# A change to a kernel

A Trainium2 kernel in raw Bass. Each change is traced through the code before it is run; then its result is given, and at the end why.

## The inputs

From the reference program:

~~~python
kernel_name = 'mk_perceiver_d2_seqx_r4_950e23'
~~~

The reference program's inputs, by name, type and shape:

~~~text
x: float32 [8, 64, 512]
ctx_512: float32 [8, 1601, 128]
L0_xattn_Wq: float32 [512, 512]
L0_xattn_Wkv_expand: float32 [1024, 128]
L0_xattn_Wout: float32 [512, 512]
L0_attn_w_qkv: float32 [512, 1536]
L0_attn_w_proj: float32 [512, 512]
L0_ffn_Wg: float32 [2, 512, 8]
L0_ffn_bg: float32 [2, 8]
L0_ffn_Wup: float32 [6, 512, 256]
L0_ffn_bup: float32 [6, 256]
L0_ffn_Wsw: float32 [6, 256, 256]
L0_ffn_bsw: float32 [6, 256]
L0_ffn_Wdn: float32 [6, 256, 512]
L0_ffn_bdn: float32 [6, 512]
L0_ffn_Wsu: float32 [512, 512]
L0_ffn_bsu: float32 [512]
L0_ffn_Wsa: float32 [256, 256]
L0_ffn_bsa: float32 [256]
L0_ffn_Wsd: float32 [512, 512]
L0_ffn_bsd: float32 [512]
L1_xattn_Wq: float32 [2048, 512]
L1_xattn_w_kc_q: float32 [16, 128, 384]
L1_xattn_w_kc_kv: float32 [16, 128, 128]
L1_xattn_W_qr: float32 [16, 384, 64]
L1_xattn_W_kr: float32 [16, 128, 64]
L1_xattn_Wo: float32 [512, 2048]
L1_attn_W_in: float32 [4384, 512]
L1_attn_conv_w: float32 [2304, 4]
L1_attn_conv_b: float32 [2304]
L1_attn_dt_bias: float32 [32]
L1_attn_A_log: float32 [32]
L1_attn_D_param: float32 [32]
L1_attn_norm_w: float32 [2048]
L1_attn_W_out: float32 [512, 2048]
L1_ffn_gate_w: float32 [512, 8]
L1_ffn_Wg: float32 [8, 512, 256]
L1_ffn_Wu: float32 [8, 512, 256]
L1_ffn_Wd: float32 [8, 256, 512]
L1_ffn_A: float32 [8, 512, 16]
L1_ffn_B: float32 [8, 16, 512]
~~~

## The kernel

This version passes the check below. Parts that the changes do not touch are left out, as marked.

~~~python
from contextlib import ExitStack
import numpy as np
import concourse.bass as bass
from concourse import mybir
F32 = mybir.dt.float32
F32R = mybir.dt.float32r
BF16 = mybir.dt.bfloat16
ALU = mybir.AluOpType
ACT = mybir.ActivationFunctionType
AX_X = mybir.AxisListType.X
P = 128
B, S, H = 8, 64, 512
T = B * S
FT = H // P
G = T // P
CTX, CD = 1601, 128
# ... lines 17 to 23 left out
QT = XQ // P
ROTARY_HEADS = 14
KT = 13
# ... lines 27 to 35 left out
    half = CHUNK // 2
# ... lines 37 to 63 left out
    pair = np.arange(XQ // 2)
# ... lines 65 to 70 left out
def shape_constants():
# ... lines 72 to 96 left out
    tiles = lambda a: a.reshape(QT, P, S).transpose(1, 0, 2)
    own = query_order()
    by_source = np.concatenate([own[P:2 * P], own[:P], own[2 * P:]])
    put("cos_q", tiles(np.cos(fq)[own]))
    put("sin_q", tiles((np.sin(fq) * sign_q)[by_source]))
# ... lines 102 to 113 left out
def lay_out(i):
# ... lines 115 to 117 left out
    def chunk(*tiles):
        chunks.append(np.concatenate(tiles, axis=1))
# ... lines 120 to 134 left out
    def up_c(e, tiles=(0, 1)):
        w, o = (i["L0_ffn_Wup"][e], 0) if e < GATED else (i["L0_ffn_Wsu"], 2 * (e - GATED))
        for m in tiles:
# ... lines 138 to 230 left out
    tiles = np.concatenate([ctx, np.zeros((B, KT * P - CTX, CD), np.float32)], axis=1)
    return {
        "x": np.ascontiguousarray(i["x"].reshape(T, FT, P).transpose(2, 1, 0)),
        "ctx_first": np.ascontiguousarray(ctx[:, :S].reshape(T, CD).T),
        "ctx": np.ascontiguousarray(tiles.reshape(B, KT, P, CD).transpose(0, 2, 1, 3)),
# ... lines 236 to 238 left out
def perceiver_stack(nc, x_in, ctx_first, ctx_in, weights, small_in, constants_in, rope_k_in, rotary_in_dram, x_out):
    starts = plan_starts()
    last_stage = LAST_STAGE
    with ExitStack() as held:
        def sb(name, shape, dt=F32, scope=None):
            return (scope or held).enter_context(nc.sbuf_tensor(name, shape, dt))
        def sem(name):
            return held.enter_context(nc.semaphore(name))
# ... lines 247 to 256 left out
        psum = held.enter_context(nc.psum_tensor("psum", [P, 8, 512], F32))
# ... lines 258 to 273 left out
        xc = sb("xc", [P, FT, T], F32, ln_scope)
        sq = sb("sq", [P, FT, T], F32, ln_scope)
# ... lines 276 to 300 left out
            pairs_p = psum[:, 5, :].rearrange("p (a g e j) -> p a g e j", a=2, g=G, e=NE)
            gate_col = sb("gate_col", [P, 4, G, 1], F32, scope)
            w_rows = sb("w_rows", [W_ROWS, T], F32R, scope)
            w_split = sb("w_split", [P, G, W_ROWS], F32R, scope)
            bias_r = sb("bias_r", [W_ROWS, H], F32R, scope)
            select_r = sb("select_r", [32 + NE, NE * P], F32R, scope)
            select_lora_r = sb("select_lora_r", [32 + NE, P], F32R, scope)
            hid = sb("hid", [P, 2, 2, T], F32, scope)
            hid_pair = sb("hid_pair", [P, 2, 2, T], F32R, scope)
            act_o = sb("act_o", [P, 2, T], F32, scope)
            mid = sb("mid", [P, 2, T], F32, scope)
            mid_pairs = sb("mid_pairs", [P, 2, 2, 2, T], F32R, scope)
            mid_pair = mid_pairs[:, 0, :, :, :]
            lora_h = sb("lora_h", [P, T], F32, scope)
            lora_w = sb("lora_w", [P, T], F32, scope)
            lora_pair = sb("lora_pair", [P, 2, T], F32R, scope)
            logit_rows = lora_w[0:NE, :]
        with ExitStack() as scope:
            hk_pair = sb("hk_pair", [P, 2, 2, T], F32R, scope)
            by_sin, shift, rotary_q = xc, xc[:, QT, :], rstd
            turned = sb("turned", [P, 2, QT, T], F32, scope)
            rotary_w = sb("rotary_w", [P, ROTARY_HEADS, QT * XR + P], F32, scope)
        with ExitStack() as scope:
            conv_acc = sb("conv_acc", [P, 2, T], F32, scope)
            bc_t = sb("bc_t", [P, 2, T], F32, scope)
            dt_s = sb("dt_s", [P, 5, G * MH], F32, scope)
            exp_a = sb("exp_a", [P, MH], F32, scope)
            g_mask = sb("g_mask", [P, G, S], F32, scope)
            xs_t = sb("xs_t", [P, 2, 2, T], F32, scope)
            silu_g = sb("silu_g", [P, 2, 2, T], F32, scope)
            decay_in = sb("decay_in", [P, 2, 2, G, 4, S], F32R, scope)
            a_pair = sb("a_pair", [P, 2, G * MH], F32R, scope)
            after_r = sb("after_r", [P, P], F32R, scope)
            mix = sb("mix", [P, G, 4, S], F32, scope)
            xdt = sb("xdt", [P, G, 4, MP], F32, scope)
            y_sum = sb("y_sum", [P, 2, T], F32, scope)
            y_sq = sb("y_sq", [P, 2, T], F32, scope)
            sq_sum = sb("sq_sum", [P, T], F32, scope)
            gated_pair = decay_in[:, :, :, :, :, :].rearrange("p b a g h t -> p (b a g h t)").rearrange(
                "p (k a t) -> p k a t", k=4, a=2)
        with ExitStack() as scope:
            ctx_pair, lat_pair = (xn[:, half, :, :].rearrange("p (b a) t -> p b a t", b=2) for half in range(2))
        ln_scope.close()
        with ExitStack() as scope:
            kv_t = sb("kv_t", [P, 2, 2, CTX + 1], F32R, scope)
            expo = sb("expo", [P, 2, 2, CTX + 1], F32, scope)
            expo_t = sb("expo_t", [P, 4, 2, 512], F32R, scope)
            out_c = sb("out_c", [P, 256], F32, scope)
            sb("clear_of_rotary_w", [P, 4, 320], F32, scope)
            q_pair = sb("q_pair", [P, 2, 2, 256], F32R, scope)
            part_max = sb("part_max", [P, 2, 4], F32, scope)
            neg_m = sb("neg_m", [P, 2], F32, scope)
            part_sum = sb("part_sum", [P, 2, 2, 3], F32, scope)
            sums = sb("sums", [P, 2, 2], F32, scope)
            kv_pair = sb("kv_pair", [P, 2, 2, KT, CD], F32R, scope)
            rope_k = sb("rope_k", [P, 2, KT, CD], F32, scope)
            kv = sb("kv", [P, KT, CD], F32, scope)
            kv_turn = sb("kv_turn", [P, KT, CD], F32, scope)
            first_keys_raw = kv_turn[:, :, :].rearrange("p k d -> p (k d)")
        inputs_in, mean_set = sem("inputs_in"), sem("mean_set")
        pair_in, x_paired = [sem("pair_in_0"), sem("pair_in_1")], sem("x_paired")
        first_values = sem("first_values")
        smalls_in = sem("smalls_in")
        chunk_in = [sem("chunk_in_0"), sem("chunk_in_1")]
        quarter_in = [sem("quarter_in_0"), sem("quarter_in_1"), sem("quarter_in_2"), sem("quarter_in_3")]
        chunk_high = sem("chunk_high")
        chunk_split = sem("chunk_split")
        pool_started = sem("pool_started")
        chunk_used = sem("chunk_used")
        setup = sem("setup")
        x_ready, x_summed = sem("x_ready"), sem("x_summed")
# ... lines 372 to 378 stand in the diff
        qk_turned, rope_steps = sem("qk_turned"), sem("rope_steps")
        scores, maxed, shifted, expd = sem("scores"), sem("maxed"), sem("shifted"), sem("expd")
        prob_turned, prob_in = sem("prob_turned"), sem("prob_in")
        attended, heads_high, heads_low = sem("attended"), sem("heads_high"), sem("heads_low")
        out_done = sem("out_done")
        logits, logits_in = sem("logits"), sem("logits_in")
        gated, gate_exp = sem("gated"), sem("gate_exp")
        gate_step = sem("gate_step")
        rows_turned, rows_in = sem("rows_turned"), sem("rows_in")
        spread, spread_in = sem("spread"), sem("spread_in")
        first, second = sem("first"), sem("second")
        hid_high, hid_low = sem("hid_high"), sem("hid_low")
        silu_done, mid_step = sem("silu_done"), sem("mid_step")
        mid_high, mid_low = sem("mid_high"), sem("mid_low")
        lora_done, lora_in = sem("lora_done"), sem("lora_in")
        bias_set = sem("bias_set")
        mixed_out = sem("mixed_out")
        second_in, second_high, second_low = sem("second_in"), sem("second_high"), sem("second_low")
        x_kept = sem("x_kept")
        hk_high, hk_low = sem("hk_high"), sem("hk_low")
        rotary_loaded = [sem("rotary_loaded_0"), sem("rotary_loaded_1"), sem("rotary_loaded_2")]
        q_halves_moved, q_rotary, q_rotary_in = sem("q_halves_moved"), sem("q_rotary"), sem("q_rotary_in")
        q_done = sem("q_done")
        heads_summed, inv_log, inverse, heads_scaled = sem("heads_summed"), sem("inv_log"), sem("inverse"), sem("heads_scaled")
        q_big = sem("q_big")
        q_by_cos, q_by_sin, q_rotated = sem("q_by_cos"), sem("q_by_sin"), sem("q_rotated")
        q_lat, q_lat_in = sem("q_lat"), sem("q_lat_in")
        tables_in, ctx_loaded = sem("tables_in"), sem("ctx_loaded")
        kv_step, kv_half = sem("kv_step"), sem("kv_half")
        first_step = sem("first_step")
        values_high, values_split = sem("values_high"), sem("values_split")
        keys_t, keys_high, keys_low = sem("keys_t"), sem("keys_high"), sem("keys_low")
        qu_high, qu_low = sem("qu_high"), sem("qu_low")
        scored = sem("scored")
        max_part, max_done = sem("max_part"), sem("max_done")
        exp_done = sem("exp_done")
        summed, inverted = sem("summed"), sem("inverted")
        exp_t, exp_t_high, exp_t_low = sem("exp_t"), sem("exp_t_high"), sem("exp_t_low")
        context_sum, context_in = sem("context_sum"), sem("context_in")
        context_done = sem("context_done")
        ctx_high, ctx_low = sem("ctx_high"), sem("ctx_low")
        lat_done, lat_high, lat_low = sem("lat_done"), sem("lat_high"), sem("lat_low")
        d_out = sem("d_out")
        bc_done = sem("bc_done")
        conv_step, conv_silu = sem("conv_step"), sem("conv_silu")
        dt_done, dt_step, dt_exp, a_exp = sem("dt_done"), sem("dt_step"), sem("dt_exp"), sem("a_exp")
        g_done, g_masked = sem("g_done"), sem("g_masked")
        xs_done, gate_done, gate_silu = sem("xs_done"), sem("gate_done"), sem("gate_silu")
        decay_low = sem("decay_low")
        decay_ready, decay_sum, decay_exp, mixed = sem("decay_ready"), sem("decay_sum"), sem("decay_exp"), sem("mixed")
        xs_turned, xdt_ready, conv_last = sem("xs_turned"), sem("xdt_ready"), sem("conv_last")
        y_done, y_added, y_gated = sem("y_done"), sem("y_added"), sem("y_gated")
        y_squared, sq_added = sem("y_squared"), sem("sq_added")
        norm_sum, norm_log, norm_inv = sem("norm_sum"), sem("norm_log"), sem("norm_inv")
        gh_high, gh_low, gh_value = sem("gh_high"), sem("gh_low"), sem("gh_value")
        e_out, e_scaled = sem("e_out"), sem("e_scaled")
        block = held.enter_context(nc.Block())
        def chunk_regions():
            n = at = 0
            for stage, widths, reps in stream_plan():
                yield stage, n, at, widths, reps
                n += len(widths) * reps
                at += sum(widths) * P * reps
        def run_region(eng, region, step):
            _, n0, at0, widths, reps = region
            ats = [at0 + P * sum(widths[:j]) for j in range(len(widths))]
            if reps == 1:
                for j, w in enumerate(widths):
                    step(n0 + j, (n0 + j) // 2, ats[j], (n0 + j) % 2, w)
                return
# ... lines 449 to 538 left out
        def _(pool):
# ... lines 540 to 605 left out
            def first_context_steps():
                half = CD // 2
                pool.wait_ge(ctx_loaded, 16)
                for a, tiles in enumerate((slice(0, 7), slice(7, KT))):
                    cos, sin, at = rope_k[:, 0, tiles, :], rope_k[:, 1, tiles, :], 4 * a
                    pool.tensor_tensor(kv_turn[:, tiles, 0:half], kv[:, tiles, half:CD], sin[:, :, 0:half], ALU.mult)
                    pool.tensor_tensor(kv_turn[:, tiles, half:CD], kv[:, tiles, 0:half], sin[:, :, half:CD],
# ... lines 613 to 615 left out
                    pool.tensor_tensor(kv[:, tiles, :], kv[:, tiles, :], cos, ALU.mult).then_inc(first_step, 1)
                    yield
                    pool.wait_ge(first_step, at + 2)
                    pool.tensor_tensor(kv[:, tiles, :], kv[:, tiles, :], kv_turn[:, tiles, :], ALU.add
# ... lines 620 to 625 left out
                    ins = pool.tensor_scalar(kv_pair[:, 0, 0, tiles, :], kv[:, tiles, :], 1.0, 1.0, ALU.mult, ALU.mult)
# ... lines 627 to 629 left out
                    ins = pool.tensor_tensor(kv_pair[:, 0, 1, tiles, :], kv[:, tiles, :],
                                             kv_pair[:, 0, 0, tiles, :].bitcast(F32), ALU.subtract)
# ... lines 632 to 741 left out
            down = base + 5 * e + 8 if e < NE - 2 else base + 5 * NE - 4 + 2 * (e - NE + 2)
            return sw, down
        def query_chunk(h):
            return DB + 2 + 2 * h if h < XH - 1 else DB + 2 * XH - 1
        def turned_batch(i, k, last):
            return 2 * i + 1 if k < 3 else 2 * i + 2 if k in (4, 5, 6) and not last else None
        TURN_BANKS = (4, 5, 7)
        KEYS_BANK = 0
        FIRST_ROWS = {(0, 0): (1, 2, 0, 4), (0, 1): (5, 6, 7, 3)}
        def row_banks(unit, r):
            return FIRST_ROWS[unit, r] if isinstance(unit, int) and (unit, r) in FIRST_ROWS else (0, 1, 2, 3)
        def pair_bank(h):
            return 1 if h % 2 == 0 else 5
        def context_groups(k, last):
            order = [("exps", q) for q in range(3, 7)]
            if turned_batch(0, k, last) is not None:
                order = ([*order[:1], ("keys", 0), *order[1:]],
                         [*order[:1], ("keys", 1), order[1], ("keys", 2), *order[2:]],
                         [("keys", 3), *order])[k % 4]
            before = [("exps", q) for q in range(3)] + order
            return [(*g, TURN_BANKS[n % 3], before[n]) for n, g in enumerate(order)]
        def f_chunks(e):
            return (FB + 3 * e, FB + 3 * e + 1) if isinstance(e, int) and e < 2 else (FB + 3 * e + 1, FB + 3 * e + 2)
        def f_down(e):
            return FB + 3 * e + 6
        HALVES = (slice(0, T // 2), slice(T // 2, T))
        def conv_bank(v, m):
            return m if v else 4 + m
        def runs(stage):
            return STAGES.index(stage) <= STAGES.index(last_stage)
        @block.tensor
        def _(pe):
            def product(out, w, act, start=False, stop=False):
                pe.matmul(out, w(0), act(0), start=start, stop=False)
                pe.matmul(out, w(0), act(1), start=False, stop=False)
                return pe.matmul(out, w(1), act(0), start=False, stop=stop)
            def tokens(pair, k):
                return lambda part: pair[:, part, k, :]
            def tile_of(slot, t):
                return lambda part: weight(slot, part, t)
            def chunk_ready(n):
                pe.wait_ge(chunk_split, n + 1)
            def open_sums(tiles=range(FT)):
                for m in tiles:
                    pe.matmul(bank(4 + m), zero_b[:, 0:P], zero_b[:, :], start=True, stop=False)
            def keep_going(k_bank, products):
                for _ in range(products):
                    pe.matmul(bank(k_bank), zero_b[:, 0:P], zero_b[:, :], start=True, stop=True)
            def means(k, tiles):
                for f in tiles:
                    pe.wait_ge(x_ready, 4 * (k - 1) + f + 1)
                    mm = pe.matmul(bank(LN_BANKS[k][0]), mean_w[:, :], x[:, f, :], start=f == 0, stop=f == FT - 1)
                if f == FT - 1:
                    mm.then_inc(ln_mean, 1)
            def summed_means(k):
                summed = SUMMED[k]
                if summed == FT:
                    for half in range(2):
                        pe.wait_ge(x_summed, SUM_STEPS[k] - 1 + half)
                        pe.matmul(bank(LN_BANKS[k][2 * half])[:, HALVES[half]], mean_w[:, :], sq[:, 0, HALVES[half]],
                                  start=True, stop=True).then_inc(ln_mean, 1)
                    return
                pe.wait_ge(x_summed, SUM_STEPS[k])
                pe.matmul(bank(LN_BANKS[k][0]), mean_w[:, :], sq[:, 0, :], start=True, stop=False)
                for f in range(summed, FT):
                    pe.wait_ge(x_ready, 4 * (k - 1) + f - summed + 1)
                    mm = pe.matmul(bank(LN_BANKS[k][0]), mean_w[:, :], x[:, f, :], start=False, stop=f == FT - 1)
                mm.then_inc(ln_mean, 1)
            def first_means():
                for pair in range(2):
                    pe.wait_ge(x_paired, pair + 1)
# ... lines 813 to 822 stand in the diff
                if pair:
                    mm.then_inc(ln_var, 1)
            def layer_norm(k, first=0, meanwhile=None):
                if not k:
                    pe.wait_ge(mean_set, 1)
                    keep_going(LN_BANKS[k][1], 10)
                    first_means()
                elif k in SUMMED:
                    summed_means(k)
                else:
                    means(k, range(first, FT))
                for half in range(2):
                    if k and not half:
                        keep_going(LN_BANKS[k][1], 6)
                    for pair in range(2):
                        square_sums(k, half, pair)
                if meanwhile is not None:
                    meanwhile()
            def half_tokens(half, f):
                return lambda part: xn[:, part, f, HALVES[half]]
            def normal_tiles(k, tiles, later=()):
                for group, (half, first_f, end_f) in enumerate(NORMAL_GROUPS):
                    now = tiles if half else [*tiles, *later]
                    pe.wait_ge(ln_high, 5 * k + group + 1)
                    for out, weights_of, _ in now:
                        for f in range(first_f, end_f):
                            w, act = weights_of(f), half_tokens(half, f)
                            pe.matmul(out[:, HALVES[half]], w(0), act(0), start=f == 0, stop=False)
                            pe.matmul(out[:, HALVES[half]], w(1), act(0), start=False, stop=False)
                    pe.wait_ge(ln_low, 5 * k + group + 1)
                    for out, weights_of, signal in now:
                        for f in range(first_f, end_f):
                            mm = pe.matmul(out[:, HALVES[half]], weights_of(f)(0), half_tokens(half, f)(1),
                                           start=False, stop=f == FT - 1)
                        if half and end_f == FT:
                            mm.then_inc(signal, 1)
                for out, weights_of, signal in later:
                    for f in range(FT):
                        mm = product(out[:, HALVES[1]], weights_of(f), half_tokens(1, f), start=f == 0, stop=f == FT - 1)
                    mm.then_inc(signal, 1)
            def slot_tile(slot, first_tile):
                return lambda f: tile_of(slot, first_tile + f)
            def wide(slot, first_tile, act, out, kts=FT, close=True):
                for k in range(kts):
                    mm = product(out, tile_of(slot, first_tile + k), tokens(act, k),
                                 start=k == 0, stop=close and k == kts - 1)
                return mm
            def attention_scores(u, masked):
                if masked:
                    pe.wait_ge(q_in, u + 1)
                    pe.wait_ge(setup, 6)
                    pe.wait_ge(k_in, FT)
                else:
                    pe.wait_ge(rope_steps, 6 * (u - FT) + 6)
                    if u > FT:
                        pe.wait_ge(inv_log, u)
                if u:
                    pe.wait_ge(shifted, 2 * u)
                for h in range(HPT if masked else 0):
                    pe.matmul(bank(3 + h)[:, 0:4 * S], ident_b[:, :], mask_b[:, :, :].rearrange("p c k -> p (c k)"),
                              start=True, stop=False)
                for c in range(4):
                    for half in range(2):
                        tokens_b = slice((4 * half + c) * S, (4 * half + c + 1) * S)
                        for h in range(HPT):
                            rows = slice(h * HD, (h + 1) * HD)
                            mm = pe.matmul(bank(3 + h)[half * S:(half + 1) * S, c * S:(c + 1) * S], q_t[rows, tokens_b],
                                           k_t[rows, u if masked else 0, tokens_b], start=not masked,
                                           stop=not masked or c == 3)
                mm.then_inc(scores, 1)
            def attention_turns(u):
# ... lines 894 to 932 left out
            def out_products(n0, banks, units, tiles, heads):
                for k in heads:
                    pe.wait_ge(heads_low, 2 * (units - FT + k + 1))
                    for m in tiles:
# ... lines 937 to 1152 left out
            if runs("D"):
# ... lines 1154 to 1193 left out
                def rotary_queries(h, k_bank=4):
# ... lines 1195 to 1203 left out
                    for side in range(2):
                        mm = pe.matmul(bank(k_bank)[side * XR:(side + 1) * XR, HALVES[side]],
                                       rotary_w[:, slot, 2 * XR:3 * XR], turned[:, h % 2, 2, HALVES[side]],
# ... lines 1207 to 1367 left out
            if runs("E"):
# ... lines 1369 to 1373 left out
                for g in range(G):
                    for k in range(FT):
                        mm = pe.matmul(bank(2)[:, g * MH:(g + 1) * MH], xc[:, k, g * P:(g + 1) * P], dt_w[:, k, :],
# ... lines 1377 to 1468 left out
                    output_chunk(c)
                    if c == 6:
                        square_means()
            if runs("F"):
                layer_norm(5, 1)
                pe.wait_ge(setup, 10)
                chunk_ready(FB)
                normal_tiles(5, [(bank(4)[0:NE, :], gate_tile(2), logits), (bank(0), slot_tile(FB % 2, 0), first),
                                 (bank(1), slot_tile(FB % 2, FT), chunk_used)])
                chunk_ready(FB + 1)
                wide((FB + 1) % 2, 0, xn, bank(2)).then_inc(second, 1)
                turn_logits(2)
                wide((FB + 1) % 2, FT, xn, bank(3)).then_inc(chunk_used, 1)
                chunk_ready(FB + 2)
                wide(FB % 2, 0, xn, bank(7)).then_inc(chunk_used, 1)
                turn_rows(2)
                pe.wait_ge(silu_done, 2 * (2 * NE + 1))
                chunk_ready(FB + 3)
                wide((FB + 3) % 2, 0, xn, bank(0)).then_inc(first, 1)
                pe.wait_ge(rows_in, 3)
                pe.matmul(bank(4), select_lora_r[:, :], w_rows[0:32 + NE, :], start=True, stop=True
                          ).then_inc(lora_done, 1)
                pe.wait_ge(lora_in, 1)
                for e in range(3):
                    spread_row(e, F_SPREAD_BANKS[e])
                wide((FB + 3) % 2, FT, xn, bank(1)).then_inc(chunk_used, 1)
                for e in range(3, 6):
                    pe.wait_ge(spread_in, SPREAD_0[2] + e - 2)
                    spread_row(e, F_SPREAD_BANKS[e])
                pe.wait_ge(mid_step, 4 * 2 * NE + 2)
                chunk_ready(FB + 4)
                wide(FB % 2, 0, xn, bank(2)).then_inc(second, 1)
                for e in range(6, NE):
                    pe.wait_ge(spread_in, SPREAD_0[2] + e - 2)
                    spread_row(e, F_SPREAD_BANKS[e])
                wide(FB % 2, FT, xn, bank(3)).then_inc(chunk_used, 1)
                chunk_ready(FB + 5)
                pe.wait_ge(lora_in, 4)
                pe.wait_ge(spread_in, SPREAD_0[2] + NE)
                for m in range(FT):
                    mm = product(bank(4 + m), tile_of((FB + 5) % 2, m), lambda part: lora_pair[:, part, :], start=True)
                mm.then_inc(chunk_used, 1)
                down(FB + 6, FB % 2, 2 * NE)
                def expert_f(e, n, slot):
                    pe.wait_ge(silu_done, 2 * (2 * NE + e))
                    two_tiles(n, slot, xn, 0, first)
                    pe.wait_ge(mid_low, 2 * (2 * NE + e))
                    two_tiles(n + 1, 1 - slot, xn, 2, second)
                    down(n + 2, slot, 2 * NE + e - 1)
                for e in range(2, NE):
                    expert_f(e, FB + 3 * e + 1, (FB + 1 + e) % 2)
                down(FB + 25, (FB + 25) % 2, 3 * NE - 1, True)
        @block.scalar
        def _(act):
            def layer_norm(k, between=None):
                def squares(half, pair):
                    act.wait_ge(ln_centred, 4 * k + 2 * half + pair + 1)
                    act.activation(sq[:, 2 * pair:2 * pair + 2, HALVES[half]], xc[:, 2 * pair:2 * pair + 2, HALVES[half]],
                                   ACT.Square).then_inc(ln_squared, 1)
                def deviation(half):
                    cols = HALVES[half]
                    act.wait_ge(ln_var, 2 * k + half + 1)
                    act.activation(rstd[:, cols], bank(LN_BANKS[k][1 + half])[:, 0:T // 2], ACT.Ln, bias=eps[:, 0:1]
                                   ).then_inc(ln_log, 1)
                    act.wait_ge(ln_log, 2 * k + half + 1)
                    act.activation(rstd[:, cols], rstd[:, cols], ACT.Exp, scale=-0.5).then_inc(ln_rstd, 1)
                def high(group):
                    half, first, end = NORMAL_GROUPS[group]
                    act.wait_ge(ln_normal, 5 * k + group + 1)
                    act.copy(xn[:, 0, first:end, HALVES[half]], xc[:, first:end, HALVES[half]]).then_inc(ln_high, 1)
                if k:
# ... lines 1540 to 1548 stand in the diff
                deviation(1)
                for group in (2, 3, 4):
                    if between is not None:
                        between(group)
                    high(group)
            def queries_in(u, n):
                act.wait_ge(chunk_used, n + 1)
                act.mul(q_t[:, :], bank(0), HD ** -0.5).then_inc(q_in, 1)
            def values_in(stage, groups=range(G)):
                for g in groups:
                    act.wait_ge(v_done, G * stage + g + 1) if stage == 0 or g < G - 1 else act.wait_ge(chunk_used, BB + 3)
                    act.copy(v_tok[:, g, :], bank(3 * stage + g)).then_inc(v_in, 1)
            def attention_exps(u):
                for pair in range(2):
                    heads = prob[:, u % 2, 2 * pair:2 * pair + 2, :, :].rearrange("p h c k -> p (h c k)")
                    act.wait_ge(shifted, 2 * u + pair + 1)
                    act.activation(heads, heads, ACT.Exp, scale=1.0 if u < FT else HD ** -0.5).then_inc(expd, 1)
            def attention_turned_in(u):
                for pair in range(2):
                    act.wait_ge(prob_turned, 2 * u + pair + 1)
                    act.copy(prob_t[:, 2 * pair:2 * pair + 2, :, :].rearrange("p h j q -> p (h j q)"),
                             bank(attention_banks(u)[0][pair])).then_inc(prob_in, 1)
            def attention_inverse(u):
                first = attention_banks(u)[1][0]
                act.wait_ge(heads_summed, u + 1)
                if u:
                    act.wait_ge(heads_scaled, 2 * u)
                act.activation(inv[:, :, :], psum[:, first:first + 2, 0:2 * P], ACT.Ln).then_inc(inv_log, 1)
                act.wait_ge(inv_log, u + 1)
                act.activation(inv[:, :, :], inv[:, :, :], ACT.Exp, scale=-1.0).then_inc(inverse, 1)
            def attention_out(u):
                for odd in range(2):
                    act.wait_ge(heads_scaled, 2 * u + odd + 1)
                    act.copy(by_parity(heads_out[:, 0, u % FT, :], odd), by_parity(heads_f[:, u % 2, :], odd)
                             ).then_inc(heads_high, 1)
            act.preload_act_table_set("natural_log_exp_and_others")
            act.wait_ge(setup, 2)
            act.wait_ge(inputs_in, 16)
            act.copy(first_pair[:, 0, :], first_raw[:, :]).then_inc(setup, 1)
            layer_norm(0, lambda group: values_in(0, ((0,), (1, 2), (3,))[group - 2]))
            for m in range(FT // 2, FT):
                act.wait_ge(keys_done, m + 1) if m < FT - 1 else act.wait_ge(chunk_used, 1)
                act.copy(k_t[:, m, :], bank(4 + m)).then_inc(k_in, 1)
            queries_in(0, 1)
            queries_in(1, 2)
            attention_exps(0)
            for u in range(FT):
                attention_turned_in(u)
                if u < FT - 1:
                    attention_exps(u + 1)
                if u < FT - 2:
                    queries_in(u + 2, u + 3)
                attention_inverse(u)
                attention_out(u)
            if runs("B"):
                layer_norm(1)
                values_in(1)
                attention_exps(FT)
                for f in range(FT):
                    attention_turned_in(FT + f)
                    attention_inverse(FT + f)
                    attention_out(FT + f)
                    if f < FT - 1:
                        attention_exps(FT + f + 1)
            def spread_copies(p, experts, banks):
                for e in experts:
                    act.wait_ge(spread, SPREAD_0[p] + e + 1)
                    act.copy(wide_w[:, e, :], bank(banks[e])).then_inc(spread_in, 1)
            def logits_copy(p):
                act.wait_ge(logits, p + 1)
                act.copy(logit_rows, bank(4)[0:NE, :]).then_inc(logits_in, 1)
# ... lines 1620 to 1649 left out
            if runs("C"):
                layer_norm(2)
                for p in range(2):
# ... lines 1653 to 1668 left out
                    for m in range(FT if p == 0 else 0):
                        act.wait_ge(second_in, m + 1)
                        act.copy(xn[:, 0, m, :], sq[:, m, :]).then_inc(second_high, 1)
# ... lines 1672 to 1872 left out
                        act.activation(bank(6 + kk), gated_tile(tile), ACT.Copy,
                                       scale=small_at("norm_w")[:, tile:tile + 1]).then_inc(gh_value, 1)
                def gated_squares(c):
                    if c >= 2:
                        act.wait_ge(y_gated, IT)
                    for kk in range(2):
                        tile = 2 * c + kk
                        if tile >= 2:
                            act.wait_ge(sq_added, tile - 1)
                        out = bank(4 + kk) if c >= 2 else y_sq[:, kk, :]
                        act.activation(out, gated_tile(tile), ACT.Square).then_inc(y_squared, 1)
                for i in range(IT // 2):
                    inner_in(i)
                    if i:
                        decay_exps(i - 1)
                    if i == IT // 2 - 1:
                        gated_high(0)
                    gate_silus(i, 0)
                    inner_silus(i)
                    gate_silus(i, 1)
                decay_exps(IT // 2 - 1)
                gated_high(1)
                gated_squares(0)
                gated_high(2)
                gated_values(2)
                gated_squares(1)
                for c in range(3, 8):
                    gated_values(c)
                    gated_high(c)
                    if c < 7:
                        gated_squares(c - 1)
                    if c >= 6:
                        gated_squares(c)
                act.wait_ge(norm_sum, 1)
                act.activation(rstd[:, :], bank(4), ACT.Ln, bias=eps[:, 0:1], scale=H / INNER).then_inc(norm_log, 1)
                act.wait_ge(norm_log, 1)
                act.activation(rstd[:, :], rstd[:, :], ACT.Exp, scale=-0.5).then_inc(norm_inv, 1)
            if runs("F"):
                layer_norm(5)
                logits_copy(2)
                gate_exps(2)
                def silus_f(e):
                    for m in range(2):
                        act.wait_ge(first, e + 1) if m == 0 else act.wait_ge(chunk_used, f_chunks(e)[0] + 1)
                        act.activation(act_o[:, m, :], bank(m), ACT.Silu).then_inc(silu_done, 1)
                def middle_high_f(e):
                    if e >= 2:
                        act.wait_ge(chunk_used, f_down(e - 2) + 1)
                    for m in range(2):
                        act.wait_ge(mid_step, 4 * (2 * NE + e) + m + 3)
                        act.copy(mid_pairs[:, e % 2, 0, m, :], bank(2 + m)).then_inc(mid_high, 1)
                silus_f(0)
                act.wait_ge(chunk_used, FB + 3)
                act.copy(lora_h[:, :], bank(7)).then_inc(lora_in, 1)
                spread_copies(2, range(6), F_SPREAD_BANKS)
                act.wait_ge(mid_step, 4 * 2 * NE + 2)
                silus_f(1)
                spread_copies(2, range(6, NE), F_SPREAD_BANKS)
                middle_high_f(1)
                for e in range(2, NE):
                    act.wait_ge(mid_step, 4 * (2 * NE + e))
                    silus_f(e)
                    middle_high_f(e)
        @block.vector
        def _(dve):
            def low(out, value, high):
                return dve.tensor_tensor(out, value, high.bitcast(F32), ALU.subtract)
            def layer_norm(k, meanwhile=None):
                def centre(half):
                    k_bank = LN_BANKS[k][2 * half if k == 3 else 0]
                    mean = bank(k_bank)[:, HALVES[half]].unsqueeze(1).broadcast_to([P, 2, T // 2])
# ... lines 1944 to 1955 stand in the diff
                    dve.wait_ge(ln_rstd, 2 * k + half + 1)
                    tiles = xc[:, first:end, cols]
                    dve.tensor_tensor(tiles, tiles, rstd[:, cols].unsqueeze(1).broadcast_to([P, end - first, T // 2]),
                                      ALU.mult).then_inc(ln_normal, 1)
                def normal_low(group):
                    half, first, end = NORMAL_GROUPS[group]
                    dve.wait_ge(ln_high, 5 * k + group + 1)
                    low(xn[:, 1, first:end, HALVES[half]], xc[:, first:end, HALVES[half]],
                        xn[:, 0, first:end, HALVES[half]]).then_inc(ln_low, 1)
                if k == 3:
                    for half in range(2):
                        add_half_pair(1, half)
                        dve.wait_ge(ln_mean, MEANS_DONE[k] - 1 + half)
                        dve.wait_ge(x_ready, 4 * k - 1 + half)
                        centre(half)
                else:
                    dve.wait_ge(ln_mean, MEANS_DONE[k])
                    if k in SUMMED:
# ... lines 1974 to 1981 stand in the diff
                normalise(1)
                for group in range(5):
                    normal_low(group)
                    if group < 3:
                        normalise(group + 2)
            def add_tile(m, k):
                dve.tensor_tensor(x[:, m, :], x[:, m, :], bank(k), ALU.add).then_inc(x_ready, 1)
            def sum_tiles(k):
                at = SUM_FIRST[k]
                for m in range(1, SUMMED[k]):
                    if m > 1:
                        dve.wait_ge(x_summed, at + m - 1)
                    dve.tensor_tensor(sq[:, 0, :], x[:, 0, :] if m == 1 else sq[:, 0, :], x[:, m, :], ALU.add
                                      ).then_inc(x_summed, 1)
            def sum_output(k, m, k_bank):
                dve.wait_ge(x_summed, SUM_FIRST[k] + SUMMED[k] - 1 + m)
                for cols in HALVES if m == FT - 1 else (slice(0, T),):
                    dve.tensor_tensor(sq[:, 0, cols], sq[:, 0, cols], bank(k_bank)[:, cols], ALU.add
                                      ).then_inc(x_summed, 1)
            def add_half_pair(pair, half):
                tiles, cols = x[:, 2 * pair:2 * pair + 2, HALVES[half]], HALVES[half]
                dve.tensor_tensor(tiles, tiles, psum[:, 4 + 2 * pair:6 + 2 * pair, cols], ALU.add).then_inc(x_ready, 1)
            def add_projection(stage, n0, banks):
                sum_tiles(stage + 1)
                for c in range(2):
                    dve.wait_ge(out_done, 2 * stage + c + 1)
                    add_tile(2, banks[2]) if c else sum_output(stage + 1, 0, banks[0])
                    dve.wait_ge(chunk_used, n0 + c + 1)
                    add_tile(3, banks[3]) if c else sum_output(stage + 1, 1, banks[1])
                add_tile(0, banks[0])
                add_tile(1, banks[1])
            dve.memset(zero_b[:, :], 0.0).then_inc(setup, 1)
            dve.memset(eps[:, :], 1e-5).then_inc(setup, 1)
            dve.memset(ones[:, :], 1.0)
            dve.memset(mean_w[:, :], 1.0 / H).then_inc(mean_set, 1)
            def first_inputs():
                dve.wait_ge(inputs_in, 16)
                dve.wait_ge(setup, 3)
                low(first_pair[:, 1, :], first_raw[:, :], first_pair[:, 0, :]).then_inc(setup, 1)
            def small_inputs():
                dve.wait_ge(smalls_in, 32)
                dve.tensor_copy(ident_b[:, :], constant("ident")).then_inc(setup, 1)
                dve.tensor_copy(mask_b[:, :, :], constant("causal").unsqueeze(1).broadcast_to([P, 4, S])).then_inc(setup, 1)
                for n, name in enumerate(("c_gate", "f_gate")):
                    w = small_at(name).rearrange("p (n k e) -> p n k e", k=FT, e=NE)
                    high, rest = (gate_w[:, part, 2 * n:2 * n + (2, 1)[n], :, :] for part in range(2))
                    dve.tensor_copy(high, w).then_inc(setup, 1)
                    dve.wait_ge(setup, 7 + 2 * n)
                    low(rest, w, high).then_inc(setup, 1)
            def rope_parts(f):
                for side, (out, raw) in enumerate(((q_t[:, :], q_raw), (k_t[:, 0, :], k_raw))):
                    dve.wait_ge(chunk_used, b_chunk(f) + 1) if side else dve.wait_ge(q_done, f + 1)
                    if f:
                        dve.wait_ge(scores, FT + f)
                    for to, table in ((out, "cos_b"), (raw[:, :], "sin_b")):
                        dve.tensor_tensor(by_batch(to), by_batch(bank(side)), over_batches(constant(table)),
                                          ALU.mult).then_inc(rope_steps, 1)
            def rope_sums(f):
                for side, out in enumerate((q_t[:, :], k_t[:, 0, :])):
                    dve.wait_ge(qk_turned, 2 * f + side + 1)
                    dve.tensor_tensor(out, out, bank(side), ALU.add).then_inc(rope_steps, 1)
            def attention_shifts(u):
                dve.wait_ge(scores, u + 1)
                score_blocks = [psum[:, 3 + 2 * pair:5 + 2 * pair, 0:4 * S].rearrange("p h (c k) -> p h c k", k=S)
                                for pair in range(2)]
                for pair in range(2):
                    dve.tensor_reduce(neg_max[:, 2 * pair:2 * pair + 2, :], score_blocks[pair], AX_X, ALU.max,
                                      negate=True).then_inc(maxed, 1)
                for pair in range(2):
                    heads = slice(2 * pair, 2 * pair + 2)
                    dve.wait_ge(maxed, 2 * u + pair + 1)
# ... lines 2053 to 2068 left out
            for pair in range(2):
                dve.wait_ge(pair_in[pair], 32)
                dve.tensor_tensor(sq[:, pair, :], x[:, 2 * pair, :], x[:, 2 * pair + 1, :], ALU.add).then_inc(x_paired, 1)
# ... lines 2072 to 2222 left out
            if runs("C"):
# ... lines 2224 to 2230 left out
                for p in range(2):
# ... lines 2232 to 2238 left out
                    for e in range(1, NE):
# ... lines 2240 to 2244 left out
                        if p and e == 2:
                            for m in range(FT):
                                dve.tensor_tensor(x[:, m, :], x[:, m, :], xc[:, m, :], ALU.add).then_inc(x_kept, 1)
# ... lines 2248 to 2251 left out
                    for m in range(FT):
                        sum_ready(p, m, last_chunk)
                        if p == 0:
                            dve.tensor_tensor(sq[:, m, :], xc[:, m, :], bank(4 + m), ALU.add).then_inc(second_in, 1)
                            if m:
                                dve.wait_ge(second_high, m)
                                low(xn[:, 1, m - 1, :], sq[:, m - 1, :], xn[:, 0, m - 1, :]).then_inc(second_low, 1)
# ... lines 2259 to 2263 left out
                    if p == 0:
                        dve.wait_ge(second_high, FT)
                        low(xn[:, 1, FT - 1, :], sq[:, FT - 1, :], xn[:, 0, FT - 1, :]).then_inc(second_low, 1)
# ... lines 2267 to 2448 left out
                dve.tensor_copy(after_r[:, :], constant("after"))
# ... lines 2450 to 2605 left out
~~~

## The check

Each version is built for the chip and then run in the instruction-level simulator with its race detector on. The run must end, and the outputs must be finite and agree with the reference within bounds. A version can fail by a data race, a semaphore race, a deadlock, NaN or inf, wrong values, a read of memory that it has not written, or a refusal by the build. The simulator fills memory that was never written with NaN and refuses most reads of bytes that still belong to an earlier tile.

## Change 1, to the kernel above

~~~diff
--- before.py
+++ after.py
@@ -372,7 +372,6 @@
         ln_mean, ln_centred, ln_squared, ln_var = sem("ln_mean"), sem("ln_centred"), sem("ln_squared"), sem("ln_var")
         ln_log, ln_rstd, ln_normal = sem("ln_log"), sem("ln_rstd"), sem("ln_normal")
         ln_high, ln_low = sem("ln_high"), sem("ln_low")
-        ln_squared_late = sem("ln_squared_late")
         stored = sem("stored")
         v_done, keys_done = sem("v_done"), sem("keys_done")
         q_in, k_in, v_in = sem("q_in"), sem("k_in"), sem("v_in")
@@ -813,10 +812,9 @@
                     mm = pe.matmul(bank(LN_BANKS[0][0]), mean_w[:, :], sq[:, pair, :], start=pair == 0, stop=pair == 1)
                 mm.then_inc(ln_mean, 1)
             def square_sums(k, half, pair):
-                if half and k:
-                    pe.wait_ge(ln_squared_late, 2 * (k - 1) + pair + 1)
-                else:
-                    pe.wait_ge(ln_squared, 2 * k + 2 * min(k, 1) + 2 * half + pair + 1)
+                pe.wait_ge(ln_squared, 4 * k + 2 * half + pair + 1)
+                if half and not pair:
+                    pe.wait_ge(ln_centred, 4 * k + 4)
                 for f in (2 * pair, 2 * pair + 1):
                     mm = pe.matmul(bank(LN_BANKS[k][1 + half])[:, 0:T // 2], mean_w[:, :], sq[:, f, HALVES[half]],
                                    start=f == 0, stop=f == FT - 1)
@@ -1540,9 +1538,8 @@
                     act.preload_act_table_set("natural_log_exp_and_others")
                 squares(0, 0)
                 squares(0, 1)
-                if not k:
-                    squares(1, 0)
-                    squares(1, 1)
+                squares(1, 0)
+                squares(1, 1)
                 deviation(0)
                 high(0)
                 high(1)
@@ -1944,12 +1941,6 @@
                     for pair in range(2):
                         dve.tensor_tensor(xc[:, 2 * pair:2 * pair + 2, HALVES[half]], x[:, 2 * pair:2 * pair + 2, HALVES[half]],
                                           mean, ALU.subtract).then_inc(ln_centred, 1)
-                def late_squares():
-                    dve.wait_ge(ln_centred, 4 * k + 4)
-                    for pair in range(2):
-                        tiles = xc[:, 2 * pair:2 * pair + 2, HALVES[1]]
-                        dve.tensor_tensor(sq[:, 2 * pair:2 * pair + 2, HALVES[1]], tiles, tiles, ALU.mult
-                                          ).then_inc(ln_squared_late, 1)
                 def normalise(group):
                     half, first, end = NORMAL_GROUPS[group]
                     cols = HALVES[half]
@@ -1974,8 +1965,6 @@
                         dve.wait_ge(x_ready, 4 * k)
                     centre(0)
                     centre(1)
-                if k:
-                    late_squares()
                 if meanwhile is not None:
                     meanwhile()
                 normalise(0)
~~~

### Trace

1. The hunks in order.
 - Declarations: the semaphore `ln_squared_late` is removed.
 - PE `square_sums(k, half, pair)`: one wait, `ln_squared >= 4k + 2*half + pair + 1`. At half 1, pair 0 there is also `ln_centred >= 4k + 4`. It touches `sq` and bank `LN_BANKS[k][1 + half]`.
 - ACT `layer_norm`: `squares(1, 0)` and `squares(1, 1)` run for every k, ahead of `deviation(0)`. They read `xc` half 1 and write `sq` half 1.
 - DVE `layer_norm`: the definition of `late_squares` is removed.
 - DVE `layer_norm`: the call `if k: late_squares()` between `centre` and `meanwhile` is removed.

2. Names. The printed users of `ln_squared_late` are its declaration, the wait in `square_sums` and the increment in `late_squares`, and all three go. The left-out ranges cannot be checked for another use.

3. Count of `ln_squared`. Its printed increment is in `squares`, on ACT: `ACT.Square).then_inc(ln_squared, 1)`.
 - Old arithmetic: norm 0 gave 4 and each later norm gave 2, so norm k starts at 2k+2 for k≥1. That is the old `2 * k + 2 * min(k, 1)`.
 - New arithmetic: 4 per norm, in the order (0,0), (0,1), (1,0), (1,1), so norm k starts at 4k.
 - k=0: PE waits for 1, 2, 3, 4. k=1: 5, 6, 7, 8. k=3: 13 to 16. k=5: 21 to 24.
 - Each matches the increment made by the square of the same half and pair. One engine makes them all, and the Trainium skill states that ScalarE's queue is strict FIFO, so a value names one square. The count closes.

4. Count of `ln_centred`. `centre(half)` increments it once per pair, so 4 per norm, all on DVE. ACT `squares(half, pair)` waits for `4k + 2*half + pair + 1`; at k=2 that is 9, 10, 11, 12. The new PE wait at k=2 is 12, the fourth centring. At k=0 it is 4, which is reached as well, since `centre(0)` and `centre(1)` run there too. It is a plain threshold with a single incrementing engine, so a second waiting engine adds no ambiguity.

5. Why does PE need that `ln_centred` wait? The variance of half 1 goes into `bank(LN_BANKS[k][2])`. `centre` reads the mean from `LN_BANKS[k][0]`, or for k=3 at half 1 from `LN_BANKS[3][2]`.
 - For k=3 the sum therefore lands in the very bank that the centring reads. For other k the constants are not printed and the banks may coincide.
 - The square of (1,0) needs only `ln_centred >= 4k + 3`. Without more, PE could write while the centring of pair 1, increment 4k+4, still reads.
 - The Trainium skill's PSUM page makes a TensorE write beside a VectorE read of one bank and quadrant an error, so this would be a real collision.
 - The old code was covered because `late_squares` itself began with `dve.wait_ge(ln_centred, 4 * k + 4)`. The new `if half and not pair: pe.wait_ge(ln_centred, 4 * k + 4)` stands before the first matmul of half 1 and restores exactly that.

6. Could ACT overwrite `sq` half 1 while it still carries the mean's input? `summed_means` feeds `sq[:, 0, :]`, or its halves, to PE.
 - For k≠3, DVE passes `ln_mean >= MEANS_DONE[k]` before any `centre`, so the whole read is over before `ln_centred` reaches 4k+1.
 - For k=3, `centre(1)` follows `dve.wait_ge(ln_mean, MEANS_DONE[k] - 1 + half)` with half 1, so the mean matmul of half 1 is done before 4k+3. `squares(1, 0)` waits for that value.
 - The DVE writes of `sq` in `sum_output` precede the mean matmuls by `x_summed`, and so precede ACT's write.

7. Is `xc` half 1 read before it is written, or after it is normalised?
 - Written: `squares(1, 0)` reads pair 0 after 4k+3 and `squares(1, 1)` reads pair 1 after 4k+4. Those increments are attached to the DVE subtractions that produce these tiles.
 - Overwritten: `normalise` multiplies `xc` in place after `dve.wait_ge(ln_rstd, 2 * k + half + 1)`. For half 1 this is 2k+2, which comes from `deviation(1)`. That step waits for `ln_var` 2k+2, which PE raises only after the square sums of half 1, hence after both ACT squares.
 - Groups 0 and 1 must be half 0, as ACT runs `high(0)` and `high(1)` before `deviation(1)`. Their writes are disjoint from half 1.

8. Does `sq` half 1 survive until PE has read it, and is its next writer ordered? The next printed DVE writers are `sum_tiles` and `second_in`, after the norm. DVE's last normalisations need `ln_rstd` 2k+2, which follows PE's reads. The chain ACT square, PE, ACT deviation, DVE covers both the write-write and the read-write pair.

9. Aliased memory. `sq` and `xc` belong to `ln_scope`, which closes, and `kv_t` and its neighbours are then placed in freed space. Could a stage D access to those bytes have been ordered only against DVE's write? ACT's new squares start from `ln_centred`, whose increments follow in DVE order everything that preceded `late_squares`, so ACT inherits that knowledge. On the later side, PE's reads of half 1 end after the ACT writes, and those reads already had to be ordered before any reuse. The DVE call that passes a `meanwhile` body is in left-out lines. ACT's squares of half 0 already ran beside them, so a body touching half 0 of `sq` would have met those.

10. Deadlock. ACT now waits for 4k+3 and 4k+4 before `deviation(0)`. What does `centre(1)` need?
 - For k≠3: nothing beyond what `centre(0)` needed.
 - For k=3: `add_half_pair(1, 1)`, `ln_mean` of half 1 and `x_ready`. PE issues both mean products in `summed_means` before any `square_sums`. Their waits are on `x_summed`, raised by earlier DVE instructions. `x_ready` is raised by DVE's own add.
 - None of these waits for `deviation(0)` or `high`. `meanwhile` and `normalise(0)` come after both centrings, so DVE cannot stall on ACT first.
 - PE's half 0 sums wait for 4k+1 and 4k+2, which ACT raises before it reaches half 1. No cycle appears.

11. Operands and values. The new Square has the form of the half 0 one: fp32 SBUF to fp32 SBUF on 128 partitions, with only the column slice changed. k=0 already used it with half 1. It gives x·x, as the removed multiply did. The Trainium skill allows ScalarE SBUF access and lists square among the functions with a 1 ULP budget. No allocation grows and one semaphore is freed.

12. Weighing. The square of half 1 moves from DVE to ACT with its count rewritten consistently. The riskiest new access is PE opening the half 1 variance bank while DVE still reads the mean from it. `pe.wait_ge(ln_centred, 4 * k + 4)` closes it. What remains open lies only in left-out lines. The forecast is that the version passes.

Verdict before the run: it passes the check (chance of passing: 94 in 100).

### Result

The version passed the check. It also gave the right result on a Trainium2 chip.

## Why change 1 passed

A near version failed with a data race:

~~~text
PsumBankConflict: PSUM bank conflict (core 0): PE WRITE(psum) and the earlier DVE READ(psum) both use PSUM bank 2, partitions 0-31, and nothing orders them: the earlier instruction is DVE instruction #356 and engine PE is only synchronized with DVE instructions through #355.
Prior Instruction I-13577 : DVE TensorTensor out=[dt.float32@xc_set+1280:[[2048, 128], [512, 2], [1, 256]]] in=[dt.float32@x_set+1280:[[2048, 128], [512, 2], [1, 256]], dt.float32@psum_set+1280:[[4096, 128], [0, 2], [1, 256]]] op=AluOpType.subtract  update:S[ln_centred]++1
[cut]
~~~

From that version to this one:

~~~diff
--- before.py
+++ after.py
@@ -814,4 +814,6 @@
             def square_sums(k, half, pair):
                 pe.wait_ge(ln_squared, 4 * k + 2 * half + pair + 1)
+                if half and not pair:
+                    pe.wait_ge(ln_centred, 4 * k + 4)
                 for f in (2 * pair, 2 * pair + 1):
                     mm = pe.matmul(bank(LN_BANKS[k][1 + half])[:, 0:T // 2], mean_w[:, :], sq[:, f, HALVES[half]],
~~~

The weak spot is the PSUM bank that holds the mean of half 1. `centre(1)` reads it in two DVE subtractions, one per pair, and `square_sums` for half 1 writes `bank(LN_BANKS[k][1 + half])`. For `k == 3`, `centre` itself takes `LN_BANKS[k][2 * half ...]`, so both use `LN_BANKS[3][2]`.

The wait on `ln_squared` for half 1, pair 0 reaches DVE only through ACT's square, which waited for `4 * k + 3`: the first subtraction of that half. The second subtraction, `4 * k + 4`, may still be reading.

The near version lacked only the two added lines. Its message shows this: PE writes bank 2 while DVE #356, a subtraction updating `ln_centred` over tiles 2 and 3 (`x_set+1280`) and reading `psum_set+1280`, is unordered, and PE is synchronized only through #355, likely the subtraction of pair 0. The read at column 256 of bank 2 is half 1. That the norm is `k == 3` is likely; the message does not print k.

`pe.wait_ge(ln_centred, 4 * k + 4)` now orders that read before the first write. The removed `late_squares` carried the same wait. The rule is the message's bank conflict, matched by the PSUM page of the Trainium skill.

The trace in hindsight. The forecast was right, and step 5 decided it: it names the exact hazard that the near version's run shows, and the line that closes it. The counts of steps 3 and 4 recompute: 4 per norm, 13 to 16 at `k == 3`, with `ln_centred` 16 as the new threshold.

No step's conclusion is false. Step 9 overstates one point: `squares(1, 0)` waits only for `4 * k + 3`, so it does not follow everything that preceded `late_squares`; the subtraction of `4 * k + 4` came before it too, as step 5 has it.

Step 9 rested on the left-out call that passes a `meanwhile` body and on the unprinted allocation order, and its statement about memory reuse was partly a guess. Steps 2 and 7 leaned on unprinted lines and on `NORMAL_GROUPS`. The pass settles these doubts for the simulator, and the chip run gave the right result.

To carry over. When work moves from one engine to another and its old semaphore goes, check what the old producer's wait also ordered; here a per-pair square no longer proved that the second mean read of a PSUM bank was done before PE wrote that bank.
